# Ordering between the tensor engine's transposes of the routing tables and the vector engine's capacity search in the MoE gating block

A Trainium2 kernel in raw Bass, reviewed for correctness before it was run.

## The reference

~~~python
import numpy as np
import jax
import jax.numpy as jnp
def _softmax(x, axis=-1):
    return jax.nn.softmax(x, axis=axis)
def _gelu(x):
    return jax.nn.gelu(x, approximate=True)
def _silu(x):
    return jax.nn.silu(x)
def _sigmoid(x):
    return jax.nn.sigmoid(x)
def _layernorm(x, axis=-1, eps=1e-05):
    m = jnp.mean(x, axis=axis, keepdims=True)
    v = jnp.var(x, axis=axis, keepdims=True)
    return (x - m) / jnp.sqrt(v + eps)
def _scatter_add(tgt, idx, src, axis=0):
    return tgt.at[idx].add(src)
def _segment_sum(src, seg, n):
    return jax.ops.segment_sum(src, seg, n)
kernel_name = 'mk_adaln_d1_jaxref_r8_d476bd'
def setup_inputs(seed: int=0):
    np.random.seed(seed)
    _w = jnp.asarray
    def _L0_attn_setup():
        import jax, jax.numpy as jnp
        import numpy as np
        B, N, DIM = (2, 256, 128)
        H, DH = (16, 64)
        EPS = 1e-12
        def _l2norm(t):
            n = jnp.sqrt(jnp.sum(t * t, axis=-1, keepdims=True))
            return t / jnp.maximum(n, EPS)
        key = jax.random.key(seed)
        ks = jax.random.split(key, 8)
        inner = H * DH
        s = 0.02
        return {'x': jax.random.normal(ks[0], (B, N, DIM), dtype=jnp.float32), 'Wq': jax.random.normal(ks[1], (inner, DIM), dtype=jnp.float32) * s, 'Wk': jax.random.normal(ks[2], (inner, DIM), dtype=jnp.float32) * s, 'Wv': jax.random.normal(ks[3], (inner, DIM), dtype=jnp.float32) * s, 'Wo': jax.random.normal(ks[4], (DIM, inner), dtype=jnp.float32) * s, 'bo': jnp.zeros((DIM,), dtype=jnp.float32), 'q_scale': jnp.ones((H, 1, DH), dtype=jnp.float32), 'k_scale': jnp.ones((H, 1, DH), dtype=jnp.float32)}
    _L0_attn_in = _L0_attn_setup()
    def _L0_ffn_setup():
        import jax, jax.numpy as jnp
        import numpy as np
        import math
        B, T, C = (4, 256, 128)
        E, K = (8, 2)
        EH, SH = (256, 512)
        CAP_FACTOR = 1.25
        SCALING = 1.0
        FC_MULT = 1.0
        def _capacity(N, k):
            avg = math.ceil(N * k / E)
            return max(int(math.ceil(avg * CAP_FACTOR)), 1)
        key = jax.random.key(seed)
        ks = jax.random.split(key, 6)
        sd = 0.02
        return {'x': jax.random.normal(ks[0], (B, T, C), jnp.float32), 'proj_w': jax.random.normal(ks[1], (E, C), jnp.float32) * sd, 'proj_b': jnp.zeros((E,), jnp.float32), 'expert_bias': jnp.zeros((E,), jnp.float32), 'fc1_w': jax.random.normal(ks[2], (E, EH, C), jnp.float32) * sd, 'fc1_b': jnp.zeros((E, EH), jnp.float32), 'fc2_w': jax.random.normal(ks[3], (E, C, EH), jnp.float32) * sd, 'fc2_b': jnp.zeros((E, C), jnp.float32), 'sh1_w': jax.random.normal(ks[4], (SH, C), jnp.float32) * sd, 'sh1_b': jnp.zeros((SH,), jnp.float32), 'sh2_w': jax.random.normal(ks[5], (C, SH), jnp.float32) * sd, 'sh2_b': jnp.zeros((C,), jnp.float32)}
    _L0_ffn_in = _L0_ffn_setup()
    _L0_c = _w((lambda *s: np.random.randn(*s).astype(np.float32) * 0.05)(8, 128))
    _L0_wmod = _w((lambda *s: np.random.randn(*s).astype(np.float32) * 0.05)(128, 6 * 128) * 128 ** (-0.5))
    _d = {'L0_attn_x': _L0_attn_in['x'], 'L0_attn_Wq': _L0_attn_in['Wq'], 'L0_attn_Wk': _L0_attn_in['Wk'], 'L0_attn_Wv': _L0_attn_in['Wv'], 'L0_attn_Wo': _L0_attn_in['Wo'], 'L0_attn_bo': _L0_attn_in['bo'], 'L0_attn_q_scale': _L0_attn_in['q_scale'], 'L0_attn_k_scale': _L0_attn_in['k_scale'], 'L0_ffn_proj_w': _L0_ffn_in['proj_w'], 'L0_ffn_proj_b': _L0_ffn_in['proj_b'], 'L0_ffn_expert_bias': _L0_ffn_in['expert_bias'], 'L0_ffn_fc1_w': _L0_ffn_in['fc1_w'], 'L0_ffn_fc1_b': _L0_ffn_in['fc1_b'], 'L0_ffn_fc2_w': _L0_ffn_in['fc2_w'], 'L0_ffn_fc2_b': _L0_ffn_in['fc2_b'], 'L0_ffn_sh1_w': _L0_ffn_in['sh1_w'], 'L0_ffn_sh1_b': _L0_ffn_in['sh1_b'], 'L0_ffn_sh2_w': _L0_ffn_in['sh2_w'], 'L0_ffn_sh2_b': _L0_ffn_in['sh2_b'], 'L0_c': _L0_c, 'L0_wmod': _L0_wmod}
    _x0 = _d['L0_attn_x']
    _d['L0_attn_x'] = jax.random.normal(jax.random.fold_in(jax.random.key(seed), 1), (8, 512, 128), dtype=_x0.dtype)
    del _x0
    return _d
def reference(L0_attn_x, L0_attn_Wq, L0_attn_Wk, L0_attn_Wv, L0_attn_Wo, L0_attn_bo, L0_attn_q_scale, L0_attn_k_scale, L0_ffn_proj_w, L0_ffn_proj_b, L0_ffn_expert_bias, L0_ffn_fc1_w, L0_ffn_fc1_b, L0_ffn_fc2_w, L0_ffn_fc2_b, L0_ffn_sh1_w, L0_ffn_sh1_b, L0_ffn_sh2_w, L0_ffn_sh2_b, L0_c, L0_wmod):
    def _L0_attn_ref(x, Wq, Wk, Wv, Wo, bo, q_scale, k_scale):
        import jax, jax.numpy as jnp
        import numpy as np
        B, N, DIM = (2, 256, 128)
        H, DH = (16, 64)
        EPS = 1e-12
        def _l2norm(t):
            n = jnp.sqrt(jnp.sum(t * t, axis=-1, keepdims=True))
            return t / jnp.maximum(n, EPS)
        b, n, _ = x.shape
        q = jnp.einsum('bnd,ed->bne', x, Wq).reshape(b, n, H, DH).transpose(0, 2, 1, 3)
        k = jnp.einsum('bnd,ed->bne', x, Wk).reshape(b, n, H, DH).transpose(0, 2, 1, 3)
        v = jnp.einsum('bnd,ed->bne', x, Wv).reshape(b, n, H, DH).transpose(0, 2, 1, 3)
        q = _l2norm(q) * q_scale
        k = _l2norm(k) * k_scale
        attn = jnp.einsum('bhid,bhjd->bhij', q, k) * DH ** (-0.5)
        attn = jax.nn.softmax(attn, axis=-1)
        out = jnp.einsum('bhij,bhjd->bhid', attn, v)
        out = out.transpose(0, 2, 1, 3).reshape(b, n, H * DH)
        return jnp.einsum('bne,de->bnd', out, Wo) + bo
    def _L0_ffn_ref(x, proj_w, proj_b, expert_bias, fc1_w, fc1_b, fc2_w, fc2_b, sh1_w, sh1_b, sh2_w, sh2_b):
        import jax, jax.numpy as jnp
        import numpy as np
        import math
        B, T, C = (4, 256, 128)
        E, K = (8, 2)
        EH, SH = (256, 512)
        CAP_FACTOR = 1.25
        SCALING = 1.0
        FC_MULT = 1.0
        def _capacity(N, k):
            avg = math.ceil(N * k / E)
            return max(int(math.ceil(avg * CAP_FACTOR)), 1)
        Bx, Tx, Cx = x.shape
        N = Bx * Tx
        xf = x.reshape(N, Cx)
        z = xf @ proj_w.T + proj_b
        s = jax.nn.sigmoid(z) + expert_bias
        logits = jnp.log(jnp.clip(s, 1e-12)) * SCALING
        probs = jax.nn.softmax(logits, axis=-1)
        topk_w, topk_idx = jax.lax.top_k(probs, K)
        topk_w = topk_w / jnp.clip(topk_w.sum(-1, keepdims=True), 1e-12)
        pair_e = topk_idx.reshape(-1)
        pair_w = topk_w.reshape(-1)
        pair_tok = jnp.repeat(jnp.arange(N), K)
        cap = _capacity(N, K)
        assigned = pair_e[None, :] == jnp.arange(E)[:, None]
        wmat = jnp.where(assigned, pair_w[None, :], -jnp.inf)
        kept_w, kept_pair = jax.lax.top_k(wmat, cap)
        valid = kept_w > -jnp.inf
        kept_w = jnp.where(valid, kept_w, 0.0)
        kept_tok = pair_tok[kept_pair]
        xe = xf[kept_tok]
        h = jax.nn.gelu(jnp.einsum('ecd,ehd->ech', xe, fc1_w) + fc1_b[:, None, :], approximate=False)
        oe = jnp.einsum('ech,edh->ecd', h, fc2_w) + fc2_b[:, None, :]
        contrib = oe * kept_w[..., None]
        y = jnp.zeros((N, Cx), x.dtype).at[kept_tok.reshape(-1)].add(contrib.reshape(-1, Cx))
        sh = jax.nn.gelu(xf @ sh1_w.T + sh1_b, approximate=False) @ sh2_w.T + sh2_b
        return ((sh + y) * FC_MULT).reshape(Bx, Tx, Cx)
    x = L0_attn_x
    mod = (_silu(L0_c) @ L0_wmod).reshape(L0_c.shape[0], 6, 1, -1)
    sa, ca, ga, sb, cb, gb = (mod[:, 0], mod[:, 1], mod[:, 2], mod[:, 3], mod[:, 4], mod[:, 5])
    ga = (2 * (ga >= 0) - 1) * jnp.maximum(jnp.abs(ga), 0.25)
    gb = (2 * (gb >= 0) - 1) * jnp.maximum(jnp.abs(gb), 0.25)
    h = _layernorm(x, axis=-1) * (1 + ca) + sa
    x = x + ga * _L0_attn_ref(h, L0_attn_Wq, L0_attn_Wk, L0_attn_Wv, L0_attn_Wo, L0_attn_bo, L0_attn_q_scale, L0_attn_k_scale)
    h = _layernorm(x, axis=-1) * (1 + cb) + sb
    x = x + gb * _L0_ffn_ref(h, L0_ffn_proj_w, L0_ffn_proj_b, L0_ffn_expert_bias, L0_ffn_fc1_w, L0_ffn_fc1_b, L0_ffn_fc2_w, L0_ffn_fc2_b, L0_ffn_sh1_w, L0_ffn_sh1_b, L0_ffn_sh2_w, L0_ffn_sh2_b)
    return x
_drawn_inputs = setup_inputs
def setup_inputs(seed=0):
    import zlib
    import numpy as np
    out = dict(_drawn_inputs(seed))
    spreads = {'L0_attn_bo': (0.0, 0.322),
     'L0_attn_q_scale': (1.0, 0.6),
     'L0_attn_k_scale': (1.0, 0.6),
     'L0_ffn_proj_b': (0.0, 0.8),
     'L0_ffn_expert_bias': (0.0, 0.482),
     'L0_ffn_fc1_b': (0.0, 0.8),
     'L0_ffn_fc2_b': (0.0, 0.632),
     'L0_ffn_sh1_b': (0.0, 0.8),
     'L0_ffn_sh2_b': (0.0, 0.362)}
    factors = {'L0_attn_Wq': 8.0,
     'L0_attn_Wk': 8.0,
     'L0_attn_Wv': 8.0,
     'L0_attn_Wo': 8.0,
     'L0_ffn_proj_w': 4.628,
     'L0_ffn_fc1_w': 8.0,
     'L0_ffn_fc2_w': 8.0,
     'L0_ffn_sh1_w': 4.223,
     'L0_ffn_sh2_w': 3.836}
    for name, (base, spread) in spreads.items():
        noise = np.random.default_rng([zlib.crc32(name.encode()), seed]).standard_normal(out[name].shape)
        drawn = base * np.exp(spread * noise) if base else spread * noise
        out[name] = jnp.asarray(drawn.astype(out[name].dtype))
    for name, factor in factors.items():
        out[name] = (out[name] * factor).astype(out[name].dtype)
    return out
~~~

## The kernel before

This version failed with a data race:

~~~text
PsumBankConflict: PSUM bank conflict (core 0): DVE READ(T2) and the earlier PE WRITE(T2) both use PSUM bank 4, partitions 0-31, and nothing orders them: the earlier instruction is PE instruction #8082 and engine DVE is only synchronized with PE instructions through #8080. Two engines may not access one 2048-byte PSUM bank within the same 32-partition quadrant at the same time, reads included and whether or not their bytes overlap (here partitions 0-127 on PE and 0-127 on DVE): the bank is one single-ported RAM per partition and the hardware does not arbitrate. On trn2 the NEFF runs to completion and NRT reports TRAINIUM_NC_ERROR_TYPE_PSUM_COLLISION (NRT_EXEC_COMPLETED_WITH_ERR, code 1004), a colliding read can return corrupted data and a colliding Activation or DVE write is mostly dropped; measured for every pairing of a PE write, an Activation read or write and a DVE read or write in one block, clean across quadrants and across banks. Order the two with a semaphore wait, or put them on different banks. (neuron-cc's scheduler fences such pairs, in a pass concourse does not run; Tile serializes the accesses to each PSUM bank.)
Prior Instruction I-9275 :  PE Matmult out=[dt.float32@T2_set+896:[[1024, 128], [1, 128]]] in=[dt.float32@ident_set:[[128, 128], [1, 128]], dt.float32@weight_set+128:[[256, 128], [1, 128]]] start_tensor_calc=True stop_tensor_calc=True is_transpose=True tile_size=(128, 128) tile_position=(0, 0)  update:S[turned]++1
[cut]
~~~

Parts that the change does not touch are left out, as marked.

~~~python
from contextlib import ExitStack
import concourse.bass as bass
from concourse import mybir
P = 128
ALU = mybir.AluOpType
ACT = mybir.ActivationFunctionType
AX = mybir.AxisListType
F32 = mybir.dt.float32
F32R = mybir.dt.float32r
I32 = mybir.dt.int32
U32 = mybir.dt.uint32
LN_EPS = 1e-5
NORM_EPS = 1e-12
CLIP = 1e-12
MIN_GATE = 0.25
EXPERTS_PER_TOKEN = 2
CAP_NUM, CAP_DEN = 5, 4
RSQRT_MAGIC = float(0x5F3759DF)
SA, CA, GA, SB, CB, GB, GA_BO, GB_B2 = range(8)
QL, KL, KH, QH = range(4)
def after(engine, semaphore, value):
    if not (isinstance(value, int) and value <= 0):
# ... lines 23 to 37 left out
NEWTON_OPS = 12
def adaln_attention_moe(nc, x, Wq, Wk, Wv, Wo, bo, q_scale, k_scale, proj_w, proj_b, expert_bias,
                        fc1_w, fc1_b, fc2_w, fc2_b, sh1_w, sh1_b, sh2_w, sh2_b, c, wmod, out):
    B, N, C = x.shape
    H, DH = q_scale.shape[0], q_scale.shape[2]
    E, EH = fc1_b.shape
    SH = sh1_b.shape[0]
    NT = N // P
    HP = H // 2
    TT = B * NT
    T = B * N
    CAP = -(-(-(-T * EXPERTS_PER_TOKEN // E)) * CAP_NUM // CAP_DEN)
    S_TILES = 2 * NT
# ... lines 51 to 53 left out
    with ExitStack() as whole:
        whole.enter_context(nc.allow_non_contiguous_dma(reason="a few small vectors go on partitions"))
        def alloc(scope):
            def sb(name, shape, dt=F32):
                return scope.enter_context(nc.sbuf_tensor(name, shape, dt))
            def pb(name, shape=(P, 512)):
                return scope.enter_context(nc.psum_tensor(name, list(shape), F32))
            def sem(name):
                return scope.enter_context(nc.semaphore(name))
# ... lines 63 to 81 left out
        TILES = SH // P + E * (EH // P)
        SHT = SH // P
# ... lines 84 to 103 left out
        with ExitStack() as scope:
# ... lines 105 to 316 left out
            S_BANK, O_BANK, PJ_BANK = bank[0:3], bank[5], bank[6]
            FRONT_BANKS = bank[0:7] + bank[0:1]
            XT_BANK = M_BANK = bank[7]
# ... lines 320 to 361 left out
            LAST = B - 1
# ... lines 363 to 890 left out
        with ExitStack() as scope:
            sb, pb, sem = alloc(scope)
            ROUTE = TT * E
            SPAN = ROUTE // P
# ... lines 895 to 909 left out
            gate_scratch = nc.dram_tensor("gate_scratch", [P, ROUTE], F32).ap()
            scratch_rows = gate_scratch.rearrange("(t e) k -> e t k", e=E)
            with ExitStack() as scope2:
# ... lines 913 to 923 left out
                routed = sem("routed")
                turned = sem("turned")
                thr = sem("thr")
                fin_in = sem("fin_in")
# ... lines 928 to 967 left out
                BITS = 30
                SEARCHES = BITS // 2
                assert SHT % 2 == 0 and SHT * (B - 1) // 2 <= SEARCHES <= SHT * B // 2
                TOP = 2 * (SEARCHES - 1)
# ... lines 972 to 974 left out
                def in_pairs(tile):
                    return tile[:].rearrange("p (t h) e -> p t h e", h=SPAN)
                def weight_group(j):
                    low, high, raw = (up_l, up_h, raw_up) if j % 2 == 0 else (down_l, down_h, raw_down)
                    k = 4 * (j // 2)
                    flat = [w[:, k:k + 4].rearrange("p r c -> p (r c)") for w in (low, high)]
                    return flat[0], flat[1], act_out[:, j % 2], raw[:, k:k + 4]
                GROUPS = 2 * TILES // 4
                LAG2 = 3
                TURN_BANK, FIN_BANK, STATE_BANK, COUNT_BANK = bank[4:8]
                rankedT_ps, probT_ps = TURN_BANK[:, 0:ROUTE], TURN_BANK[:, ROUTE:2 * ROUTE]
                thr_u, less_u = STATE_BANK[:, 0:1].bitcast(U32), STATE_BANK[:, 4:7].bitcast(U32)
                digits = STATE_BANK[:, 8:9]
                H2_BANK, Y2_BANK = bank[0:2], bank[2]
                def chunks(engine, chunk):
                    chunk(0)
                    with engine.Fori(1, B) as c:
                        chunk(c)
                def first_chunk(c):
                    return isinstance(c, int) and c == 0
                with nc.Block() as block:
                    @block.sync
                    def _(sp):
                        sp.dma_start(up_bias[:, 0:SHT], sh1_b.rearrange("(r p) -> p r", p=P)).then_inc(s_bias, 16)
                        sp.dma_start(up_bias[:, SHT:], fc1_b.rearrange("e (r p) -> p (e r)", p=P)).then_inc(s_bias, 16)
                        sp.wait_ge(s_zero, 1)
                        sp.dma_start(b2_pad[0:E, :], fc2_b).then_inc(s_bias, 16)
                        sp.wait_ge(s_bias, 48)
                    @block.gpsimd
                    def _(pool):
                        nc.gpsimd.memset(b2_pad[:], 0.0).then_inc(s_zero, 1)
                        nc.gpsimd.iota(rev_i[:], pattern=[[-1, E]], base=E, channel_multiplier=0).then_inc(consts, 1)
                        nc.gpsimd.memset(ones[:], 1.0).then_inc(consts, 1)
                        pool.wait_ge(consts, 2)
                        nc.gpsimd.affine_select(out=earlier[:], in_=ones[:, 0:P], compare_op=ALU.is_gt, fill=0.0,
                                                base=0, pattern=[[1, P]], channel_multiplier=-1).then_inc(consts, 1)
                        nc.gpsimd.iota(apart[:], pattern=[[1, P]], base=P, channel_multiplier=-1).then_inc(consts, 1)
                        def split_group(j):
                            pool.wait_ge(s_wh, 2 * j + 2)
                            dst, hi, full, _ = weight_group(j)
                            nc.gpsimd.tensor_tensor(dst, full, hi.bitcast(F32), ALU.subtract).then_inc(s_wl, 1)
                        def chunk(c):
                            for k in range(SHT):
                                n = SHT * c + k
                                pool.wait_ge(hi2_done, n + 1)
                                nc.gpsimd.tensor_tensor(hid_l[:, k], act_out[:, k], hid_h[:, k].bitcast(F32),
                                                        ALU.subtract).then_inc(lo2_done, 1)
                        low_h2(pool, B - 1)
                        for j in range(GROUPS):
                            split_group(j)
                        nc.gpsimd.memset(gate_cols[:], 0.0).then_inc(cols_zero, 1)
                        chunks(pool, chunk)
                    @block.tensor
                    def _(pe):
                        def transpose_weights(j):
                            if j == 0:
                                pe.wait_ge(s_shared, 32)
                            if j == 2:
                                pe.wait_ge(s_up, 16)
                                pe.wait_ge(s_down, 16)
                            after(pe, s_wh, 2 * (j - 3))
                            raw = weight_group(j)[3]
                            for r in range(4):
                                last = nc.tensor.transpose(bank[j % 4][:, r * P:(r + 1) * P], raw[:, r], ident[:])
                            last.then_inc(s_wt, 1)
                        def count(m):
                            pe.wait_ge(count_in, m + 1)
                            nc.tensor.matmul(COUNT_BANK[:, 0:3], same[:], part_count[:], start=True,
                                             stop=True).then_inc(count_out, 1)
                        def turn(out, tile):
                            for h in range(SPAN):
                                last = nc.tensor.transpose(out[:, h * P:(h + 1) * P], tile[:, h], ident[:])
                            last.then_inc(turned, 1)
                        def up(c, k):
                            after(pe, gelu2_done, SHT * c + k - 1)
                            if k == 0:
                                pe.wait_ge(s_h2l, c + 1)
                            cols = bass.ts(c, N)
                            nc.tensor.matmul(H2_BANK[k % 2][:], up_h[:, k], h2_h[:, cols], start=True, stop=False)
                            nc.tensor.matmul(H2_BANK[k % 2][:], up_l[:, k], h2_h[:, cols], start=False, stop=False)
                            nc.tensor.matmul(H2_BANK[k % 2][:], up_h[:, k], h2_l[:, cols], start=False,
                                             stop=True).then_inc(up2_ready, 1)
                        def down(c, k):
                            if k == 0:
                                after(pe, shared_kept, c)
                            pe.wait_ge(lo2_done, SHT * c + k + 1)
                            nc.tensor.matmul(Y2_BANK[:], down_h[:, k], hid_h[:, k], start=(k == 0), stop=False)
                            nc.tensor.matmul(Y2_BANK[:], down_l[:, k], hid_h[:, k], start=False, stop=False)
                            nc.tensor.matmul(Y2_BANK[:], down_h[:, k], hid_l[:, k], start=False,
                                             stop=(k == SHT - 1)).then_inc(down2_done, 1)
                        def chunk(c):
                            for k in range(SHT):
                                if k % 2 == 0 and not (isinstance(c, int) and SHT * c // 2 + k // 2 >= SEARCHES):
                                    count(SHT // 2 * c + k // 2)
                                up(c, k)
                                if k >= LAG2:
                                    down(c, k - LAG2)
                                elif not first_chunk(c):
                                    down(c - 1, SHT + k - LAG2)
                        for j in range(GROUPS):
                            transpose_weights(j)
                        pe.wait_ge(s_wh, 2 * GROUPS)
                        pe.wait_ge(s_wl, GROUPS)
                        pe.wait_ge(routed, 1)
                        turn(rankedT_ps, ranked)
                        turn(probT_ps, weight)
                        chunk(0)
                        with pe.Fori(1, B - 1) as c:
                            chunk(c)
                        chunk(B - 1)
                        pe.wait_ge(fin_in, 1)
                        nc.tensor.matmul(FIN_BANK[:, 0:2], same[:], in_part[:], start=True, stop=True)
                        nc.tensor.matmul(FIN_BANK[:, 2:4], earlier[:], in_part[:], start=True, stop=True).then_inc(fin_out, 1)
                        for k in range(SHT - LAG2, SHT):
                            down(B - 1, k)
                    @block.scalar
                    def _(act):
                        nc.scalar.activation(t1[:], z_all[:], ACT.Exp, scale=-1.0).then_inc(s_sig, 1)
                        def high_group(j):
                            act.wait_ge(s_wt, j + 1)
                            after(act, s_wl, j - 1)
                            _, hi, full, _ = weight_group(j)
                            nc.scalar.activation(full, bank[j % 4][:], ACT.Copy).then_inc(s_wh, 1)
                            nc.scalar.activation(hi, bank[j % 4][:], ACT.Copy).then_inc(s_wh, 1)
                        def keep(c):
                            act.wait_ge(down2_done, SHT * (c + 1))
                            nc.scalar.activation(shared[:, bass.ts(c, N)], Y2_BANK[:], ACT.Copy).then_inc(shared_kept, 1)
                        def chunk(c):
                            for k in range(SHT):
                                n = SHT * c + k
                                if k == LAG2 and not first_chunk(c):
                                    keep(c - 1)
                                act.wait_ge(up2_ready, n + 1)
                                after(act, lo2_done, n - 3)
                                nc.scalar.activation(act_out[:, k], H2_BANK[k % 2][:], ACT.Gelu,
                                                     bias=up_bias[:, k:k + 1]).then_inc(gelu2_done, 1)
                                act.wait_ge(gelu2_done, n + 1)
                                after(act, down2_done, n - 3)
                                nc.scalar.activation(hid_h[:, k], act_out[:, k], ACT.Copy).then_inc(hi2_done, 1)
                        high_h2(B - 1)
                        for j in range(GROUPS):
                            high_group(j)
                        act.wait_ge(s_bias, 48)
                        nc.scalar.activation(gelu_warm[:], up_bias[:, 0:1], ACT.Gelu)
                        chunks(act, chunk)
                        keep(B - 1)
                    @block.vector
                    def _(dve):
                        steps = [0]
                        def link(instruction, wait=True):
                            steps[0] += 1
                            instruction.then_inc(rt, 1)
                            if wait:
                                dve.wait_ge(rt, steps[0])
                        def spread(row):
                            return row[:].unsqueeze(2).to_broadcast([P, TT, E])
                        for j in range(3):
                            link(nc.vector.memset(digit[:, j:j + 1], float((j + 1) * 2 ** TOP)), wait=(j == 2))
                        link(nc.vector.tensor_copy(cand_u[:], digit[:]))
                        link(nc.vector.tensor_scalar(digit_u[:], cand_u[:], 2, None, ALU.logical_shift_right))
                        link(nc.vector.tensor_copy(less_u, digit_u[:]))
                        link(nc.vector.memset(thr_u, 0))
                        dve.wait_ge(consts, 4)
                        link(nc.vector.tensor_copy(rev[:], rev_i[:]))
                        link(nc.vector.tensor_scalar(apart[:], apart[:], E - 1, None, ALU.bitwise_and))
                        link(nc.vector.tensor_scalar(same[:], apart[:], 0.0, None, ALU.is_equal))
                        link(nc.vector.tensor_tensor(earlier[:], earlier[:], same[:], ALU.mult))
                        rev_all = rev[:].unsqueeze(1).to_broadcast([P, TT, E])
                        dve.wait_ge(s_sig, 1)
                        link(nc.vector.tensor_scalar(t1[:], t1[:], 1.0, None, ALU.add))
                        link(nc.vector.reciprocal(t1[:], t1[:]))
                        link(nc.vector.tensor_tensor(t1[:], t1[:], ebias_row[:].unsqueeze(1).to_broadcast([P, TT, E]), ALU.add))
                        link(nc.vector.tensor_scalar(t1[:], t1[:], CLIP, None, ALU.max))
                        link(nc.vector.reduce_max(m1[:], t1[:], AX.X))
                        link(nc.vector.reciprocal(m1[:], m1[:]))
                        link(nc.vector.tensor_tensor(t1[:], t1[:], spread(m1), ALU.mult))
                        link(nc.vector.reduce_sum(m1[:], t1[:], AX.X))
                        link(nc.vector.reciprocal(m1[:], m1[:]))
                        link(nc.vector.tensor_tensor(prob[:], t1[:], spread(m1), ALU.mult))
                        def first_max(values, best, choice):
                            link(nc.vector.reduce_max(best[:], values[:], AX.X))
                            link(nc.vector.tensor_tensor(t2[:], values[:], spread(best), ALU.is_equal))
                            link(nc.vector.tensor_tensor(t2[:], t2[:], rev_all, ALU.mult))
                            link(nc.vector.reduce_max(den[:], t2[:], AX.X))
                            link(nc.vector.tensor_tensor(choice[:], rev_all, spread(den), ALU.is_equal))
                        first_max(prob, m1, top1)
                        link(nc.vector.scalar_tensor_tensor(out=t1[:], in0=top1[:], scalar=-2.0, in1=prob[:],
                                                            op0=ALU.mult, op1=ALU.add))
                        first_max(t1, m2, top2)
                        link(nc.vector.tensor_tensor(den[:], m1[:], m2[:], ALU.add))
                        link(nc.vector.tensor_scalar(den[:], den[:], CLIP, None, ALU.max))
                        link(nc.vector.reciprocal(den[:], den[:]))
                        link(nc.vector.tensor_tensor(w1[:], m1[:], den[:], ALU.mult), wait=False)
                        link(nc.vector.tensor_tensor(w2[:], m2[:], den[:], ALU.mult))
                        link(nc.vector.tensor_tensor(t1[:], top1[:], spread(w1), ALU.mult), wait=False)
                        link(nc.vector.tensor_tensor(t2[:], top2[:], spread(w2), ALU.mult))
                        link(nc.vector.tensor_tensor(by_place(weight), in_pairs(t1), in_pairs(t2), ALU.add))
                        link(nc.vector.scalar_tensor_tensor(out=t1[:], in0=top1[:], scalar=-1.0, in1=top2[:],
                                                            op0=ALU.add, op1=ALU.add))
                        nc.vector.tensor_tensor(by_place(ranked), in_pairs(t1), by_place(weight), ALU.add).then_inc(routed, 1)
                        dve.wait_ge(turned, 1)
                        link(nc.vector.tensor_copy(rankedT[:], rankedT_ps))
                        def search(m):
                            for j in range(3):
                                last = nc.vector.tensor_scalar(passed[:], rankedT[:], cand_u[:, j:j + 1].bitcast(F32), None,
                                                               ALU.is_ge, ALU.add, accum_out=part_count[:, j:j + 1])
                            last.then_inc(count_in, 1)
                            dve.wait_ge(count_out, m + 1)
                            nc.vector.tensor_scalar(enough[:], COUNT_BANK[:, 0:3], float(CAP), None, ALU.is_ge, ALU.add,
                                                    accum_out=digits).then_inc(thr, 1)
                            dve.wait_ge(thr, 5 * m + 1)
                            nc.vector.tensor_scalar(inc_u[:], digits, float(2 ** (TOP - 2 * m)), None,
                                                    ALU.mult).then_inc(thr, 1)
                            dve.wait_ge(thr, 5 * m + 2)
                            if m < SEARCHES - 1:
                                nc.vector.tensor_tensor(cand_u[:], less_u, inc_u[:].to_broadcast([P, 3]), ALU.bitwise_or)
                            nc.vector.tensor_tensor(thr_u, thr_u, inc_u[:], ALU.bitwise_or).then_inc(thr, 1)
                            nc.vector.tensor_scalar(digit_u[:], digit_u[:], 2, None, ALU.logical_shift_right).then_inc(thr, 1)
                            dve.wait_ge(thr, 5 * m + 4)
                            nc.vector.tensor_tensor(less_u, thr_u.to_broadcast([P, 3]), digit_u[:], ALU.bitwise_or).then_inc(thr, 1)
                            dve.wait_ge(thr, 5 * m + 5)
                        for m in range(SEARCHES):
                            search(m)
                        limit = thr_u.bitcast(F32)
                        link(nc.vector.tensor_scalar(passed[:], rankedT[:], limit, None, ALU.is_gt, ALU.add,
                                                     accum_out=in_part[:, 0:1]), wait=False)
                        link(nc.vector.tensor_scalar(equal[:], rankedT[:], limit, None, ALU.is_equal, ALU.add,
                                                     accum_out=in_part[:, 1:2]))
                        nc.vector.tensor_tensor_scan(run[:], ones[:], equal[:], 0.0, ALU.mult, ALU.add).then_inc(fin_in, 1)
                        dve.wait_ge(fin_out, 1)
                        link(nc.vector.tensor_scalar(room[:], FIN_BANK[:, 0:1], -1.0, float(CAP), ALU.mult, ALU.add))
                        link(nc.vector.tensor_tensor(room[:], room[:], FIN_BANK[:, 3:4], ALU.subtract))
                        link(nc.vector.scalar_tensor_tensor(out=run[:], in0=run[:], scalar=room[:], in1=equal[:],
                                                            op0=ALU.is_le, op1=ALU.mult))
                        link(nc.vector.tensor_tensor(run[:], run[:], passed[:], ALU.add))
                        nc.vector.tensor_tensor(gatesT[:], run[:], probT_ps, ALU.mult).then_inc(gT2_copied, 1)
            sb, pb, sem = alloc(scope)
            ET = TILES - SHT
            LAG = 4
            gated = sb("gated", [P, 4, N])
            mod3 = sb("mod3", [P, 2])
            H_BANK, Y_BANK, Z_BANK = bank[0:4], bank[4], bank[6]
            gT2_out = sem("gT2_out")
            gT2_in = sem("gT2_in")
            rows_in = [sem(f"rows_in{e}") for e in range(E)]
            ysum_done = sem("ysum_done")
            up_ready = sem("up_ready")
            gelu_done = sem("gelu_done")
            gated_done = sem("gated_done")
            hi_done = sem("hi_done")
            lo_even = sem("lo_even")
            lo_odd = sem("lo_odd")
            down_done = sem("down_done")
            mod3_done = sem("mod3_done")
            yc_done = sem("yc_done")
            z3_ready = sem("z3_ready")
            out_done = sem("out_done")
            stored = sem("stored")
            def over_all(engine, batch):
                batch(0)
                with engine.Fori(1, B) as b:
                    batch(b)
            def none_before(b):
                return isinstance(b, int) and b == 0
            with nc.Block() as block:
                @block.sync
                def _(sp):
                    def store(b):
                        sp.wait_ge(out_done, b + 1)
                        sp.dma_start(out_tok[bass.ds(b, 1)].rearrange("o p t c -> p (o t) c"),
                                     x1_all[:, bass.ts(b, NT)]).then_inc(stored, 16)
                    def load_gates(b, e):
                        after(sp, gated_done, ET * (b - 1) + 2 * (e + 1))
                        sp.dma_start(gate_rows[:, e].rearrange("p (t k) -> p t k", t=NT // SPAN),
                                     scratch_rows[e, bass.ts(b, NT // SPAN)].partition_broadcast(P)).then_inc(rows_in[e], 16)
                    def batch(b, store_too=True):
                        for e in range(E):
                            if e == E // 2 and store_too:
                                store(b - 2)
                            load_gates(b, e)
                    sp.wait_ge(gT2_copied, 1)
                    sp.dma_start(gate_scratch, gatesT[:]).then_inc(gT2_out, 16)
                    sp.wait_ge(gT2_out, 16)
                    load_gates(0, 0)
                    sp.wait_ge(cols_zero, 1)
                    sp.dma_start(gate_cols[0:E].rearrange("e (t k) -> e t k", k=ROUTE), scratch_rows).then_inc(gT2_in, 16)
                    for e in range(1, E):
                        load_gates(0, e)
                    batch(1, False)
                    with sp.Fori(2, B) as b:
                        batch(b)
                    store(B - 2)
                    store(B - 1)
                    sp.wait_ge(stored, 16 * B)
                @block.tensor
                def _(pe):
                    def up(b, k):
                        after(pe, gelu_done, ET * b + k - 3)
                        cols = bass.ts(b, N)
                        o, w = H_BANK[k % 4][:], SHT + k
                        nc.tensor.matmul(o, up_h[:, w], h2_h[:, cols], start=True, stop=False)
                        nc.tensor.matmul(o, up_l[:, w], h2_h[:, cols], start=False, stop=False)
                        nc.tensor.matmul(o, up_h[:, w], h2_l[:, cols], start=False, stop=True).then_inc(up_ready, 1)
                    def down(b, k):
                        if k == 0:
                            after(pe, ysum_done, b)
                            if none_before(b):
                                pe.wait_ge(gT2_in, 16)
                            nc.tensor.matmul(Y_BANK[:], b2_pad[:], gate_cols[:, bass.ts(b, N)], start=True, stop=False)
                        pe.wait_ge((lo_even, lo_odd)[k % 2], ET // 2 * b + k // 2 + 1)
                        w = SHT + k
                        nc.tensor.matmul(Y_BANK[:], down_h[:, w], hid_h[:, k % 4], start=False, stop=False)
                        nc.tensor.matmul(Y_BANK[:], down_l[:, w], hid_h[:, k % 4], start=False, stop=False)
                        nc.tensor.matmul(Y_BANK[:], down_h[:, w], hid_l[:, k % 4], start=False,
                                         stop=(k == ET - 1)).then_inc(down_done, 1)
                    def back_to_tokens(b):
                        pe.wait_ge(yc_done, b + 1)
                        after(pe, out_done, b)
                        for t in range(NT):
                            last = nc.tensor.transpose(Z_BANK[:, t * P:(t + 1) * P], yT[:, t * P:(t + 1) * P], ident[:])
                        last.then_inc(z3_ready, 1)
                    def batch(b):
                        for k in range(ET):
                            if k == LAG - 1 and not none_before(b):
                                down(b - 1, ET - 1)
                            up(b, k)
                            if k >= LAG:
                                down(b, k - LAG)
                            elif k < LAG - 1 and not none_before(b):
                                down(b - 1, ET + k - LAG)
                            if k == 8 and not none_before(b):
                                back_to_tokens(b - 1)
                    over_all(pe, batch)
                    for k in range(ET - LAG, ET):
                        down(B - 1, k)
                    back_to_tokens(B - 1)
                @block.scalar
                def _(act):
                    def high(b, k):
                        n = ET * b + k
                        act.wait_ge(gated_done, n + 1)
                        after(act, down_done, n - 3)
                        nc.scalar.activation(hid_h[:, k % 4], gated[:, k % 4], ACT.Copy).then_inc(hi_done, 1)
                    def take_sum(b):
                        act.wait_ge(ysum_done, b + 1)
                        act.wait_ge(mod3_done, b + 1)
                        after(act, z3_ready, b)
                        nc.scalar.activation(yT[:], y_sum[:], ACT.Identity, scale=mod3[:, 0:1],
                                             bias=mod3[:, 1:2]).then_inc(yc_done, 1)
                    def batch(b):
                        for k in range(ET):
                            n = ET * b + k
                            act.wait_ge(up_ready, n + 1)
                            after(act, gated_done, n - 3)
                            nc.scalar.activation(act_out[:, k % 4], H_BANK[k % 4][:], ACT.Gelu,
                                                 bias=up_bias[:, SHT + k:SHT + k + 1]).then_inc(gelu_done, 1)
                            if k >= 1:
                                high(b, k - 1)
                            elif not none_before(b):
                                high(b - 1, ET - 1)
                            if k == 6 and not none_before(b):
                                take_sum(b - 1)
                    over_all(act, batch)
                    high(B - 1, ET - 1)
                    take_sum(B - 1)
                @block.vector
                def _(dve):
                    def low(b, k):
                        dve.wait_ge(hi_done, ET * b + k + 1)
                        nc.vector.tensor_tensor(hid_l[:, k % 4], gated[:, k % 4], hid_h[:, k % 4].bitcast(F32),
                                                ALU.subtract).then_inc(lo_odd, 1)
                    def add_shared(b):
                        dve.wait_ge(down_done, ET * (b + 1))
                        after(dve, yc_done, b)
                        nc.vector.tensor_tensor(y_sum[:], Y_BANK[:], shared[:, bass.ts(b, N)], ALU.add).then_inc(ysum_done, 1)
                    def take_mod3(b):
                        after(dve, yc_done, b)
                        for j, v in enumerate((GB, GB_B2)):
                            last = nc.vector.tensor_copy(mod3[:, j:j + 1], modT[:, v, bass.ts(b, 1)])
                        last.then_inc(mod3_done, 1)
                    def add_residual(b):
                        dve.wait_ge(z3_ready, b + 1)
                        rows = x1_all[:, bass.ts(b, NT)]
                        nc.vector.tensor_tensor(rows, Z_BANK[:].rearrange("p (t c) -> p t c", t=NT), rows,
                                                ALU.add).then_inc(out_done, 1)
                    def batch(b):
                        for k in range(ET):
                            n = ET * b + k
                            if k % 2 == 0:
                                dve.wait_ge(rows_in[k // 2], 16 * (b + 1))
                            if k == LAG - 1 and not none_before(b):
                                add_shared(b - 1)
                            dve.wait_ge(gelu_done, n + 1)
                            after(dve, (lo_even, lo_odd)[k % 2], ET // 2 * b + k // 2 - 1)
                            nc.vector.tensor_tensor(gated[:, k % 4], gate_rows[:, k // 2], act_out[:, k % 4],
                                                    ALU.mult).then_inc(gated_done, 1)
                            if k % 2 == 0 and k > 0:
                                low(b, k - 1)
                            elif k == 0 and not none_before(b):
                                low(b - 1, ET - 1)
                            if k == LAG and not none_before(b):
# ... lines 1376 to 1391 left out
_INS = ["L0_attn_x", "L0_attn_Wq", "L0_attn_Wk", "L0_attn_Wv", "L0_attn_Wo", "L0_attn_bo", "L0_attn_q_scale",
# ... lines 1393 to 1395 left out
def kernel(**inputs):
# ... lines 1397 to 1401 left out
    for name in _INS:
        a = np.ascontiguousarray(inputs[name])
        arrays[f"in_{name}"] = a
        args.append(nc.dram_tensor(f"in_{name}", a.shape, mybir.dt.from_np(a.dtype), kind="ExternalInput").ap())
    shape = arrays["in_L0_attn_x"].shape
    args.append(nc.dram_tensor("out_0", shape, F32, kind="ExternalOutput").ap())
# ... lines 1408 to 1411 left out
~~~

## The change

The routing block transposes two tables, `ranked` and `weight`, into the two halves of one PSUM bank. The vector engine then copies the ranked half to SBUF and searches for each expert's capacity threshold. The vector engine now starts that copy only when both tables have been turned, so the tensor engine has finished with the bank before it is read. The weight half stays in PSUM and is multiplied into the gates at the end of the search.

~~~diff
--- before.py
+++ after.py
@@ -1171,9 +1171,9 @@
                         link(nc.vector.tensor_tensor(by_place(weight), in_pairs(t1), in_pairs(t2), ALU.add))
                         link(nc.vector.scalar_tensor_tensor(out=t1[:], in0=top1[:], scalar=-1.0, in1=top2[:],
                                                             op0=ALU.add, op1=ALU.add))
                         nc.vector.tensor_tensor(by_place(ranked), in_pairs(t1), by_place(weight), ALU.add).then_inc(routed, 1)
-                        dve.wait_ge(turned, 1)
+                        dve.wait_ge(turned, 2)
                         link(nc.vector.tensor_copy(rankedT[:], rankedT_ps))
                         def search(m):
                             for j in range(3):
                                 last = nc.vector.tensor_scalar(passed[:], rankedT[:], cand_u[:, j:j + 1].bitcast(F32), None,
~~~

## The check

The check is the build for the chip, then a run in the instruction-level simulator with its race detector on. The run must end, and the outputs must be finite and agree with the reference within bounds. The ways it can end:

A. it passes
B. a data race: two accesses to the same memory (SBUF, PSUM or DRAM) that nothing orders, a PSUM bank conflict among them
C. a semaphore race: a wait that different increments can meet, or an increment or clear that is not ordered with a wait and can change what the wait sees
D. deadlock or hang: instructions wait on each other for ever, whether the build finds the cycle, the simulator stops, or the run times out
E. NaN or inf turns up in an output or on the way
F. wrong values: finite, but they differ from the reference by more than the check allows
G. a read of memory that was never written or still holds another tile's data, or an access out of bounds
H. the build refuses the kernel: no space, an operand or instruction that the hardware rules do not allow, or a check of the builder such as low-precision accumulation
I. the chip stops the program with an error

## The review, before the run

Sizes: B=8, N=512, E=8, NT=4, TT=32, ROUTE=256, SPAN=2, SHT=4, TILES=20, GROUPS=10, CAP=1280, SEARCHES=15.

**TURN_BANK (bank 4).** `turn(rankedT_ps, ranked)` and `turn(probT_ps, weight)` each issue two transposes, and each puts one `turned` increment on its last. The count ends at exactly 2, so `dve.wait_ge(turned, 2)` can be met. PE completes in order, so the value 2 covers all four transposes, including the one at column 384 that the old report named (PE #8082). The PSUM page of the Trainium skill makes bank and quadrant the unit of conflict, so waiting for the ranked half alone was not enough.

No later PE instruction in this block writes bank 4. The late read in `gatesT = run * probT_ps` is therefore covered by the same wait. The next writer is `Y_BANK` in the following block. Its first matmul waits `gT2_in`, which follows `gT2_copied`, and that is raised by the `gatesT` multiply.

**Deadlock from the longer wait.** Both turns come before `chunk(0)` and need only `routed`, `s_wh` and `s_wl`. None of these waits on anything the vector engine does after `routed`. Safe.

**Other banks in the block.** The old run stopped here, so the code after this point needs its own check.
- Banks 0–3: group j waits `s_wh >= 2*(j-3)`, which is both ACT reads of group j-4. `up(0,0)` follows `s_wh >= 20`.
- Banks 0–1: `up` number n waits `gelu2_done >= n-1`, the reader of n-2. Safe.
- Bank 2: `keep(c-1)` waits `down2_done >= 4c`, and `down(c,0)` waits `shared_kept >= c`. At k=3 ACT does `keep` before its gelu, while PE issues `up(c,3)` and then `down(c,0)`. No cycle.
- Bank 7: PE writes after `count_in >= m+1`; DVE reads after `count_out >= m+1`. The next `count_in` follows that read in DVE order.
- Bank 5: one write pair, ordered by `fin_in` and `fin_out`. The second `start=True` clears bits only, and nothing accumulates afterwards.
- Bank 6: `thr_u`, `less_u` and `digits` are touched by DVE alone.

**Search counts.** Chunks give m = 2c + k//2, from 0 to 15. The guard drops m=15 in the unrolled last chunk, so PE makes 15 counts for 15 searches. `thr` rises by 5 per search, and the waits at 5m+1, 5m+2, 5m+4 and 5m+5 match the instruction order. `cand_u` has no increment of its own, but it precedes increments on the same engine that are waited for before the next read. `passed` is overwritten three times per search without a wait. These are in-order writes on one engine and nothing reads them between.

**Search values.** Candidates start at (j+1)·2^28 and the digits step down two bits per search to 2^0 at m=14. The products are exact in fp32 and fit uint32. Unchosen pairs hold -1 and never pass a non-negative candidate. If fewer than 1280 pairs are chosen, the threshold stays 0 and all positive weights pass.

**Shared hidden tiles.** `act_out[:, 0:2]` passes from the weight split to the first gelu. Pool's last reads are ordered through `s_wl >= 10` on PE and then `up2_ready`. `hid_h`, `hid_l` and `act_out` use four slots with waits at n-3. Safe.

**Expert block.** `up` waits `gelu_done >= n-3` on four banks. `Y_BANK` is handed over by `down_done` and `ysum_done`, and `Z_BANK` by `z3_ready` and `out_done`. Odd `lo` counts work out: at b≥1, k=3, 8b is reached by the `low(b-1, 15)` issued at k=0. Loads into `gate_rows` wait for the previous batch's `gated_done`.

**Uninitialised reads.** `b2_pad` and `gate_cols` are zeroed before their partial DMAs, ordered by `s_zero` and `cols_zero`. The PSUM state columns `thr_u` and `less_u` are written before the first search.

**Least trust.** The hand-over at the end of the routing block deserves the least. Banks, `act_out` and freed SBUF are reused there, and several cases rest on the block boundary ordering the engines. The edit does not touch that, and the earlier block boundary had already been crossed in the old run.

Chances: A 0.87, B 0.05, C 0.01, D 0.02, E 0.01, F 0.02, G 0.01, H 0.005, I 0.005.

Forecast: A

## The result

The version failed with a data race.

~~~text
RaceCondition: Single-core race (core 0)
WRITE(passed) without proper synchronization with prior op WRITE(passed) which is DVE instruction #1566, but this WRITE is only synchronized with DVE instructions through #1565.
Prior Instruction I-9638 : DVE TensorScalarPtr wait:S[rt]>=42 out=[dt.float32@passed_set:[[256, 128], [1, 256]], dt.float32@part_count_set:[[3, 128], [1, 1]]] in=[dt.float32@rankedT_set:[[256, 128], [1, 256]], dt.float32@cand_u_set:[[3, 128], [1, 1]]] op0=AluOpType.is_ge reverse0=False op1=AluOpType.add reverse1=False apply_transpose=False is_tensor_scalar_addr=False is_scalar_tensor_tensor=False is_tensor_tensor_scan=False negate_second_output=False 
Current Instruction I-9639 : DVE TensorScalarPtr out=[dt.float32@passed_set:[[256, 128], [1, 256]], dt.float32@part_count_set+1:[[3, 128], [1, 1]]] in=[dt.float32@rankedT_set:[[256, 128], [1, 256]], dt.float32@cand_u_set+1:[[3, 128], [1, 1]]] op0=AluOpType.is_ge reverse0=False op1=AluOpType.add reverse1=False apply_transpose=False is_tensor_scalar_addr=False is_scalar_tensor_tensor=False is_tensor_tensor_scan=False negate_second_output=False 
~~~

## The repair

A later version passed the same check. Against the failing version:

~~~diff
--- before.py
+++ after.py
@@ -1170,19 +1170,19 @@
                         link(nc.vector.tensor_tensor(t2[:], top2[:], spread(w2), ALU.mult))
                         link(nc.vector.tensor_tensor(by_place(weight), in_pairs(t1), in_pairs(t2), ALU.add))
                         link(nc.vector.scalar_tensor_tensor(out=t1[:], in0=top1[:], scalar=-1.0, in1=top2[:],
                                                             op0=ALU.add, op1=ALU.add))
                         nc.vector.tensor_tensor(by_place(ranked), in_pairs(t1), by_place(weight), ALU.add).then_inc(routed, 1)
                         dve.wait_ge(turned, 2)
                         link(nc.vector.tensor_copy(rankedT[:], rankedT_ps))
                         def search(m):
                             for j in range(3):
-                                last = nc.vector.tensor_scalar(passed[:], rankedT[:], cand_u[:, j:j + 1].bitcast(F32), None,
+                                last = nc.vector.tensor_scalar((passed, equal, run)[j][:], rankedT[:], cand_u[:, j:j + 1].bitcast(F32), None,
                                                                ALU.is_ge, ALU.add, accum_out=part_count[:, j:j + 1])
                             last.then_inc(count_in, 1)
                             dve.wait_ge(count_out, m + 1)
                             nc.vector.tensor_scalar(enough[:], COUNT_BANK[:, 0:3], float(CAP), None, ALU.is_ge, ALU.add,
                                                     accum_out=digits).then_inc(thr, 1)
                             dve.wait_ge(thr, 5 * m + 1)
                             nc.vector.tensor_scalar(inc_u[:], digits, float(2 ** (TOP - 2 * m)), None,
                                                     ALU.mult).then_inc(thr, 1)
                             dve.wait_ge(thr, 5 * m + 2)
~~~

## Why

**The fault.** It lies in `search`, a few lines below the edit:

~~~text
for j in range(3):
    last = nc.vector.tensor_scalar(passed[:], rankedT[:], cand_u[:, j:j + 1].bitcast(F32), None,
                                   ALU.is_ge, ALU.add, accum_out=part_count[:, j:j + 1])
last.then_inc(count_in, 1)
~~~

Three vector instructions write the whole of `passed`, one after another. Only the third carries an increment, and no wait stands between them. The accumulator outputs go to three different columns of `part_count`. The elementwise output is the same 256 columns of all 128 partitions each time.

**How the message comes about.** The prior instruction writes `part_count_set` at offset 0, so it is j=0. The current one writes offset 1, so it is j=1.

The prior instruction carries `wait:S[rt]>=42`. Counting the `link` calls from the top of the vector block gives 11 up to `earlier`, 21 up to `prob`, 26 after the first `first_max` and 27 after the `-2.0` step. It is 32 after the second `first_max`, 41 after the `-1.0` step, and 42 at the copy into `rankedT`. The prior instruction is therefore j=0 of the first search, m=0.

The wait on 42 orders that instruction after the copy. The j=1 instruction has no wait of its own, so it is known to follow only what j=0 was already known to follow. The tool puts this as "only synchronized with DVE instructions through #1565", while the write to `passed` is #1566. The checker did not count program order on the vector engine as ordering these two writes to the same bytes.

**Why it appeared now.** The edit to `dve.wait_ge(turned, 2)` did not create this fault, because the loop is unchanged. The version before stopped at the PSUM conflict on bank 4. In this run the copy out of that bank went through, and the next unordered pair was reached. The edit stays in the version that passed.

**The repair.** One line changes: the output becomes `(passed, equal, run)[j][:]`. Each of the three instructions in a trip now has its own tensor, so no two writes overlap and no wait is needed between them.

The borrowed tensors are free at that point. Nothing reads `equal` or `run` before the search loop ends. After it, `equal` is rewritten by the `is_equal` step and `run` by the scan, and only then are they read.

Reuse in the next trip is ordered. The third instruction raises `count_in`, the tensor engine's `count` waits for that and raises `count_out`, and the vector engine waits on `count_out` and then on `thr` before the next trip. The last trip ends with `thr >= 75`, which also covers the rewriting after the loop.

The repair removes the overlap itself; it does not hide it from the checker. It changes no result, because the elementwise outputs inside the search are never read. Only the `part_count` columns are. An increment on each of the first two instructions, with a wait on it before the next, would also order the writes, at the price of two more stalls per search (not run).

**Not settled.** The check stops at its first fault, so the failing run shows nothing about the code after m=0, j=1. The later version passed the same check; the one-line difference is the whole change between the two.

## On a chip

Probably only the checker objects: by the code, nothing reads the three elementwise results in `passed` during the search, and `passed` is rewritten after ordered waits before it is used, so whichever write lands last does no harm. The VectorE page of the Trainium skill reports stale same-engine reads after unsynchronised writes, but measures no pair of overlapping writes, so nothing shown says how the two would land.

## The review in hindsight

The review found the exact place and closed it wrongly: "`passed` is overwritten three times per search without a wait. These are in-order writes on one engine and nothing reads them between."

It assumed that issue order on one engine counts as ordering, and that a dead value cannot be a race. The second half is a fair argument about results. The check, however, asks whether two accesses to the same bytes are ordered, and a pair of writes is enough.

The code itself gave the warning. `link` makes the vector engine wait on its own `rt` after nearly every step. Every use of `wait=False` shown in that block is followed by an instruction with a different output: `w1` then `w2`, `t1` then `t2`, separate columns of `digit`, `passed` then `equal`. The loop in `search` is the one spot in that block's vector code where consecutive unwaited instructions write the same bytes.

The VectorE page's finding that its DRAIN is not a data-visibility fence should also have kept same-engine order from being taken for granted.

On the edit itself the review was right: `turned` reaches 2, and the wait covers the transposes of the second table without a deadlock. It also saw that the code past the old stopping point needed its own check. Its doubt then went to the hand-over at the end of the block, not to this loop.

## What to carry to other kernels

When a run stopped early at one race, review the code just past that point as if it were new, since the fix may only uncover the next unordered pair. On one engine, list consecutive instructions with no wait between them and compare their outputs, including elementwise outputs that serve only as a by-product of an accumulator. Two overlapping vector-engine writes failed the race check here even though nothing read the value. Separate scratch tensors, reused only after a wait that covers the earlier writes, remove the overlap without a stall.
